# A change to a kernel

A Trainium2 kernel in raw Bass. Each change is traced through the code before it is run; then its result is given, and at the end why.

## The inputs

The reference program's inputs, by name, type and shape:

~~~text
L0_attn_data: float32 [4, 512, 512]
L0_attn_mask: int32 [512, 512]
L0_attn_weight: float32 [512, 512]
L0_attn_bias: float32 [512]
L0_ffn_c1_w: float32 [16, 512]
L0_ffn_c2_w: float32 [1792, 16]
L0_ffn_w1: float32 [1792, 512]
L0_ffn_w2t: float32 [1792, 512]
L1_attn_Wqkv: float32 [512, 384]
L1_attn_bqkv: float32 [384]
L1_attn_Wo: float32 [128, 512]
L1_attn_bo: float32 [512]
L1_ffn_base_w: float32 [512, 512]
L1_ffn_base_b: float32 [512]
L1_ffn_A: float32 [64, 512]
L1_ffn_B: float32 [16, 512, 64]
L1_ffn_router_w: float32 [16, 512]
~~~

## The kernel

This version passes the check below. Parts that the changes do not touch are left out, as marked.

~~~python
from contextlib import ExitStack
import concourse.bass as bass
import numpy as np
from concourse import mybir
P = 128
BANK = 512
ALU = mybir.AluOpType
ACT = mybir.ActivationFunctionType
AX = mybir.AxisListType
F32 = mybir.dt.float32
F32R = mybir.dt.float32r
BF16 = mybir.dt.bfloat16
I32 = mybir.dt.int32
# ... lines 14 to 33 left out
):
    B, S, D = x_in.shape
    IT = w1.shape[0]
    INTER = IT * P
    RANK = c2_w.shape[0]
    DH = wo.shape[0]
    E = experts
    R = a_w.shape[2] - E
    SEG = 32
    KD = D // P
# ... lines 44 to 50 stand in the diff
    EPS = 1e-5
    QK_SCALE = float(DH) ** -0.5
    Q = P // 4
    assert D == BANK and S == BANK and DH == P and RANK <= Q and E <= Q and R * 2 == P and IT % 2 == 0
    x_rows = x_in.rearrange("b (t p) d -> b p t d", p=P)
    out_rows = out.rearrange("b (t p) d -> b p t d", p=P)
    mid = nc.dram_tensor("mid_state", (B, S, D), F32, kind="Internal").ap()
    mid_rows = mid.rearrange("b (t p) d -> b p t d", p=P)
    ctx = ExitStack()
    with ctx:
        def sem(name):
            return ctx.enter_context(nc.semaphore(name))
        class Span:
            def __init__(self, start):
                self.start = self.end = start
            def take(self, name, shape, dt=F32):
                t = nc.alloc_sbuf_tensor_at(name, shape, dt, offset=self.end)
                size = int(np.prod(shape[1:])) * mybir.dt.size(dt)
                self.end += -(-size // 32) * 32
                return t
        def raw_at(name, shape, offset):
# ... lines 72 to 83 stand in the diff
        xT_hi = both.take("xT_hi", [P, KD, S], F32R)
        xT_lo = both.take("xT_lo", [P, KD, S], F32R)
        bn = both.take("bn", [P, TT, 6])
        mean_var = both.take("mean_var", [P, TT, 2])
        rstd = both.take("rstd", [P, TT])
        bias_a = both.take("bias_a", [P, D])
        bias_b = both.take("bias_b", [P, D])
        bqkv_col = both.take("bqkv_col", [P, 3])
        comb = both.take("comb", [P, TT, 2 * Q])
# ... lines 93 to 104 left out
        c1_nat = span_c.take("c1_nat", [P, KD, RANK])
# ... lines 106 to 109 left out
        ws_hi = span_s.take("ws_hi", [P, KD, D], F32R)
        ws_raw = raw_at("ws_raw", [P, KD, D], span_s.end)
        ws_lo = span_s.take("ws_lo", [P, KD, D], F32R)
# ... lines 113 to 122 left out
        w1_raw = raw_at("w1_raw", [P, IT, KD, P], span_1l.end)
# ... lines 124 to 148 left out
        assert next_1h.end <= span_1h.end and next_1l.end <= span_1l.end
        assert next_2h.end <= span_2h.end and next_2l.end <= span_2l.end
        span_t = Span(span_2l.end)
        c2_stack = span_t.take("c2_stack", [P, INTER], F32R)
        t_stack = span_t.take("t_stack", [P, S], F32R)
        eq = span_t.take("eq", [P, BANK], BF16)
        first = span_t.take("first", [P, 2, TT, S], BF16)
# ... lines 156 to 165 stand in the diff
        qk_hi = rest_t.take("qk_hi", [P, 2, S], F32R)
        qk_lo = rest_t.take("qk_lo", [P, 2, S], F32R)
# ... lines 168 to 178 stand in the diff
        ld_c1 = sem("ld_c1")
        ld_c2 = sem("ld_c2")
        ld_mask = sem("ld_mask")
        ld_ws0 = sem("ld_ws0")
        ld_w1 = [sem(f"ld_w1_{i}") for i in range(IT)]
# ... lines 184 to 193 left out
        c2_zero = sem("c2_zero")
        c2_hi = sem("c2_hi")
        c2_split = sem("c2_split")
        ws_hi_done = sem("ws_hi_done")
        ws_split = sem("ws_split")
# ... lines 199 to 202 left out
        mask_sum = sem("mask_sum")
        mask_cnt = sem("mask_cnt")
        mask_on = sem("mask_on")
        ws0_masked = sem("ws0_masked")
# ... lines 207 to 213 stand in the diff
        xT_done = sem("xT_done")
        t_done = sem("t_done")
# ... lines 216 to 218 left out
        s0_read = sem("s0_read")
        s_biased = sem("s_biased")
        sel_done = sem("sel_done")
        seg_max = sem("seg_max")
        sel_eq = sem("sel_eq")
        sel_count = sem("sel_count")
        turns = sem("turns")
        ld_first = [sem(f"ld_first_{tt}") for tt in range(TT)]
        up_done = sem("up_done")
        relu_done = sem("relu_done")
        h_masked = sem("h_masked")
        h_hi_done = sem("h_hi_done")
        h_split = sem("h_split")
# ... lines 232 to 287 left out
        def transpose_rows(pe, g, tt, l1=False):
            pe.wait_ge(xn_ready, g * TT + tt + 1)
            for k in range(KD):
                last = nc.tensor.transpose(rows_bank(g, tt, l1)[:, k * P:(k + 1) * P],
                                           x_tile[:, tt, k * P:(k + 1) * P], ident[:])
            last.then_inc(xT_tr, 1)
        def rows_hi(act, g, tt, l1=False):
            act.wait_ge(xT_tr, g * TT + tt + 1)
            nc.scalar.activation(xT_hi[:, :, tt * P:(tt + 1) * P],
                                 rows_bank(g, tt, l1)[:].rearrange("p (k t) -> p k t", k=KD), ACT.Copy).then_inc(xT_hi_done, 1)
        def rows_lo(dve, g, tt, l1=False):
            dve.wait_ge(xT_hi_done, g * TT + tt + 1)
            cols = slice(tt * P, (tt + 1) * P)
            nc.vector.tensor_tensor(xT_lo[:, :, cols], rows_bank(g, tt, l1)[:].rearrange("p (k t) -> p k t", k=KD),
                                    xT_hi[:, :, cols].bitcast(F32), ALU.subtract).then_inc(xT_done, 1)
        def rows_stats(dve, g, tt):
# ... lines 304 to 323 stand in the diff
        def gate_sum(gp, g, tt):
            if tt == 0:
                gp.wait_ge(ld_res, g * 16 + 16)
            gp.wait_ge(s_free, g * TT + tt + 1 + TT)
            nc.gpsimd.tensor_tensor(g_tile[:, tt, :], g_tile[:, tt, :], x_res[:, tt, :], ALU.add).then_inc(rows_done, 1)
# ... lines 329 to 331 left out
        def half(i):
            return slice(i * D // 2, (i + 1) * D // 2)
# ... lines 334 to 340 stand in the diff
                last = nc.tensor.matmul(dst, a, b, start=(start and n == 0), stop=(stop and n == len(mms) - 1))
            return last
# ... lines 343 to 356 stand in the diff
        sc = [banks[4], banks[5]]
        tr = [banks[6], banks[7]]
        NROUTE = 19
# ... lines 360 to 382 stand in the diff
                sp.dma_start(bqkv_col[:], bqkv.rearrange("(j p) -> p j", p=P)).then_inc(ld_l1_small, 16)
# ... lines 384 to 389 stand in the diff
                    sp.dma_start(wqkv_raw[:], wqkv).then_inc(ld_wqkv, 16)
                    sp.dma_start(a_raw[:], a_w).then_inc(ld_wqkv, 16)
                    sp.wait_ge(s_biased, CH * TT)
                    sp.dma_start(bias_a[:], bo.rearrange("(a n) -> a n", a=1).to_broadcast([P, D])).then_inc(ld_bo, 16)
                    sp.wait_ge(up_done, (CH - 1) * IT + KD + 1)
                    sp.dma_start(base_raw[:], base_w).then_inc(ld_base, 16)
                    sp.dma_start(wo_raw[:], wo).then_inc(ld_base, 16)
                    for i in range(2):
                        part = slice(i * KE // 2, (i + 1) * KE // 2)
# ... lines 399 to 409 left out
            def chunk(c, source):
# ... lines 411 to 421 left out
                else:
                    for i in range(2):
                        sp.wait_ge(end_done, i + 1)
                        sp.dma_start(out_rows[c][:, TT - 1, half(i)], g_tile[:, TT - 1, half(i)]).then_inc(st_out, 16)
                    sp.wait_ge(st_out, CH * TT * 16 + 16)
            with sp.Fori(0, CH - 1) as c:
                chunk(c, mid_rows[c + 1])
# ... lines 429 to 444 stand in the diff
            def w2_rest(it):
                gp.wait_ge(w2_hi, it + 1)
                nc.gpsimd.tensor_tensor(w2_lo_t[:, it, :], w2_raw[:, it, :], w2_hi_t[:, it, :].bitcast(F32),
                                        ALU.subtract).then_inc(w2_lo, 1)
# ... lines 449 to 457 left out
            def head(c):
                for tt in range(TT):
                    gp.wait_ge(s0_read, c * TT + tt + 1)
                    nc.gpsimd.tensor_tensor(s_tile[:, tt, :], s_tile[:, tt, :], bias_a[:], ALU.add).then_inc(s_biased, 1)
            def next_layer():
                gp.wait_ge(t_done, CH)
                gp.memset(pick_raw[:], 0.0).then_inc(pick_ready, 1)
                for q in range(2):
                    gp.wait_ge(pick_ready, q + 1)
                    sq = pick_raw[:].rearrange("e k (h r) -> e k h r", r=R)
                    gp.affine_select(out=sq, in_=sq, compare_op=ALU.not_equal, fill=1.0, base=-q * Q,
                                     pattern=[[-EPT, KE], [-1, EPT], [0, R]], channel_multiplier=1).then_inc(pick_ready, 1)
# ... lines 470 to 490 left out
            def body(c, last):
                if last:
                    next_layer()
                rows_rstd(gp, c + 1)
                if last:
                    next_b()
                gp.wait_ge(s_biased, c * TT + TT)
                for tt in range(TT):
                    gate_product(gp, c, tt)
                for tt in range(TT):
                    gate_sum(gp, c, tt)
# ... lines 502 to 519 left out
        def _(act):
            def t_round(c):
                act.wait_ge(t_done, c + 1)
                nc.scalar.activation(t_stack[:], sels[0][:], ACT.Copy).then_inc(t_hi, 1)
            def s_read(c, tt):
                act.wait_ge(s0_done, c * TT + tt + 1)
                act.wait_ge(s_free, c * TT + tt + 1)
                nc.scalar.activation(s_tile[:, tt, :], s_bank(c, tt)[:], ACT.Copy, scale=0.5).then_inc(s0_read, 1)
# ... lines 528 to 543 stand in the diff
            def w2_round(it):
                act.wait_ge(ld_w2[it], 16)
                nc.scalar.activation(w2_hi_t[:, it, :], w2_raw[:, it, :], ACT.Copy).then_inc(w2_hi, 1)
            def next_layer(it):
                if it == 4:
                    act.wait_ge(ld_wqkv, 2 * 16)
                    nc.scalar.activation(wqkv_hi[:], wqkv_raw[:], ACT.Copy).then_inc(wqkv_hi_done, 1)
                    nc.scalar.activation(a_hi[:], a_raw[:], ACT.Copy).then_inc(wqkv_hi_done, 1)
                if it == KD + 3:
                    act.wait_ge(ld_base, 2 * 16)
                    for k in range(2):
                        nc.scalar.activation(base_hi[:, k, :], base_raw[:, k, :], ACT.Copy).then_inc(base_hi_done, 1)
                if it == KD + 4:
                    for k in range(2, KD):
                        nc.scalar.activation(base_hi[:, k, :], base_raw[:, k, :], ACT.Copy).then_inc(base_hi_done, 1)
                    nc.scalar.activation(wo_hi[:], wo_raw[:], ACT.Copy).then_inc(base_hi_done, 1)
                if it >= IT - 4:
                    i = it - (IT - 4)
# ... lines 562 to 600 stand in the diff
                    t_round(c + 1)
                act.wait_ge(down_done, c * IT + IT)
# ... lines 603 to 627 stand in the diff
                nc.scalar.activation(probs[:, tt, :], sc[tt % 2][:], ACT.Exp, bias=s_neg[:, tt:tt + 1], scale=QK_SCALE,
                                     accum_out=p_sum[:, tt:tt + 1]).then_inc(exp_done, 1)
            def prods_hi(c, kt):
                act.wait_ge(prod_done, c * KE + kt + 1)
                nc.scalar.activation(prod_hi[:, kt, :], prod[:, kt % 3, :], ACT.Copy).then_inc(prod_hi_done, 1)
# ... lines 633 to 638 left out
            def chunk(c, is_first, last):
# ... lines 640 to 681 left out
                else:
                    for i in range(2):
                        act.wait_ge(end_g, i + 1)
                        nc.scalar.activation(probs[:, TT - 1, half(i)], g_tile[:, TT - 1, half(i)], ACT.Tanh,
# ... lines 686 to 688 left out
                chunk(c, False, False)
# ... lines 690 to 727 stand in the diff
                nc.vector.tensor_tensor(part, c2_f[2 * Q:3 * Q, C2_PARTS[i]], part.bitcast(F32),
                                        ALU.subtract).then_inc(c2_split, 1)
            def t_rest(c):
                dve.wait_ge(t_hi, c + 1)
                nc.vector.tensor_tensor(t_stack[Q:2 * Q, :], sels[0][Q:2 * Q, :], t_stack[Q:2 * Q, :].bitcast(F32),
                                        ALU.subtract).then_inc(t_split, 1)
            def select(c, p, tt):
                select_largest(c, p, tt)
                select_count(c, p, tt)
            def select_largest(c, p, tt):
                n = p * TT + tt
                segs = PW[p] // SEG
                got = sels[n % 2][:, 0:PW[p]].rearrange("p (s n) -> p s n", n=SEG)
                dve.wait_ge(sel_done, c * NSEL + n + 1)
                nc.vector.reduce_max(seg_top[:, 0:segs], got, AX.X).then_inc(seg_max, 1)
                dve.wait_ge(seg_max, c * NSEL + n + 1)
                nc.vector.tensor_tensor(eq[:, 0:PW[p]].rearrange("p (s n) -> p s n", n=SEG), got,
                                        seg_top[:, 0:segs, None].to_broadcast([P, segs, SEG]),
                                        ALU.is_equal).then_inc(sel_eq, 1)
            def select_count(c, p, tt):
                n = p * TT + tt
                dve.wait_ge(sel_eq, c * NSEL + n + 1)
                turned = c * PIECES + p
                if not (isinstance(turned, int) and turned == 0):
                    dve.wait_ge(ld_first[tt], turned * 16)
                nc.vector.tensor_tensor_scan(counts[:, tt, 0:PW[p]], restart[:, 0:PW[p]], eq[:, 0:PW[p]], 0.0,
                                             ALU.mult, ALU.add).then_inc(sel_count, 1)
# ... lines 755 to 769 stand in the diff
                            rows_lo(dve, c + 1, tt)
                    if IT - 8 <= it < IT - 4:
# ... lines 772 to 788 stand in the diff
                    t_rest(c + 1)
                for tt in range(TT):
                    dve.wait_ge(tanh_done, c * TT + tt + 1)
                    nc.vector.scalar_tensor_tensor(g_tile[:, tt, :], g_tile[:, tt, :], 1.0, acc[tt][:],
# ... lines 793 to 819 stand in the diff
                steps = [0]
# ... lines 821 to 902 left out
            def chunk(c, is_first, last):
# ... lines 904 to 933 left out
                for tt in range(TT):
# ... lines 935 to 937 left out
                    if tt == TT - 1 and last:
# ... lines 939 to 942 left out
                    silu(c, tt)
                    if tt == 0 and not last:
                        for t in range(TT):
# ... lines 946 to 952 stand in the diff
                chunk(c, False, False)
            chunk(CH - 1, False, True)
        @block.tensor
        def _(pe):
            def rank_product():
                for k in range(KD):
                    for x in (xT_hi, xT_lo):
# ... lines 960 to 967 stand in the diff
            def select(c, p, tt):
                n = p * TT + tt
                if n == 0:
                    pe.wait_ge(t_split, c + 1)
# ... lines 972 to 982 stand in the diff
                                      for k in range(KD)]).then_inc(up_done, 1)
            def down_product(it, tts):
                pe.wait_ge(w2_lo, it + 1)
                for tt in tts:
                    last = three(acc[tt][:], [(h_hi[:, it % 2, rows(tt)], h_lo[:, it % 2, rows(tt)],
# ... lines 988 to 1009 stand in the diff
                pe.wait_ge(relu_done, c * IT + IT - 1)
                transpose_rows(pe, c + 1, 2)
                pe.wait_ge(relu_done, c * IT + IT)
                transpose_rows(pe, c + 1, 3)
                pe.wait_ge(h_split, c * IT + IT - 1)
                down_product(IT - 2, range(TT)).then_inc(down_done, 1)
                pe.wait_ge(h_split, c * IT + IT)
                down_product(IT - 1, range(0, 2))
                if not last:
# ... lines 1019 to 1043 stand in the diff
                body(c, False, False)
                head(c + 1)
            body(CH - 1, False, True)
# ... lines 1047 to 1057 left out
            def base(c, tt, k0=0, k1=KD):
# ... lines 1059 to 1062 left out
            def lora(c, tt, k0, k1):
                pe.wait_ge(prod_split, c * KE + k1)
                last = three(y[tt % 2][:], [(prod_hi[:, k, rows(tt)], prod_lo[:, k, rows(tt)], b_hi[:, k, :], b_lo[:, k, :])
# ... lines 1066 to 1184 left out
def kernel(**inputs):
    import concourse.bacc as bacc
    from concourse.bass_utils import run_bass_kernel_spmd
    x, w1, w2 = (np.asarray(inputs[n]) for n in ("L0_attn_data", "L0_ffn_w1", "L0_ffn_w2t"))
    D = x.shape[-1]
    KD, IT = D // P, w1.shape[0] // P
# ... lines 1191 to 1193 left out
    E, _, R = lora_b.shape
# ... lines 1195 to 1224 left out
~~~

## The check

Each version is built for the chip and then run in the instruction-level simulator with its race detector on. The run must end, and the outputs must be finite and agree with the reference within bounds. A version can fail by a data race, a semaphore race, a deadlock, NaN or inf, wrong values, a read of memory that it has not written, or a refusal by the build. The simulator fills memory that was never written with NaN and refuses most reads of bytes that still belong to an earlier tile.

## Change 1, to the kernel above

~~~diff
--- before.py
+++ after.py
@@ -44,7 +44,10 @@
     TT = S // P
     CH = B
     PIECES = -(-INTER // BANK)
-    PW = [min(BANK, INTER - p * BANK) for p in range(PIECES)]
+    PW = [INTER - BANK * (PIECES - 1)] + [BANK] * (PIECES - 1)
+    PO = [sum(PW[:p]) for p in range(PIECES)]
+    AT = [(p, j) for p in range(PIECES) for j in range(PW[p] // P)]
+    NEXT = [(p, tt) for p in range(1, PIECES) for tt in range(S // P)][2:]
     KE = E * R // P
     EPT = P // R
     SCALING = 32.0 / 64.0
@@ -72,12 +75,11 @@
             return nc.alloc_sbuf_tensor_at(name, shape, F32, offset=offset)
         both = Span(-(-nc.sbuf_base // 64) * 64)
         ident = both.take("ident", [P, P])
-        ident_bf = both.take("ident_bf", [P, P], BF16)
         restart = both.take("restart", [P, BANK], BF16)
         restart_e = both.take("restart_e", [P, TT * E])
         neg_half = both.take("neg_half", [P, TT])
-        eps = both.take("eps", [P, TT])
         x_tile = both.take("x_tile", [P, TT, D])
+        x_res_at = both.end
         x_res = both.take("x_res", [P, TT, D])
         s_tile = both.take("s_tile", [P, TT, D])
         g_tile = both.take("g_tile", [P, TT, D])
@@ -156,10 +158,9 @@
         counts = span_t.take("counts", [P, TT, BANK], BF16)
         seg_top = span_t.take("seg_top", [P, BANK // SEG])
         h = span_t.take("h", [P, 2, S])
-        before_h = Span(span_t.end)
         h_hi = span_t.take("h_hi", [P, 2, S], F32R)
         h_lo = span_t.take("h_lo", [P, 2, S], F32R)
-        mask_nat = before_h.take("mask_nat", [P, KD, D], I32)
+        mask_nat = nc.alloc_sbuf_tensor_at("mask_nat", [P, KD, D], I32, offset=x_res_at)
         rest_t = Span(span_2l.end)
         probs = rest_t.take("probs", [P, TT, S])
         qkv = rest_t.take("qkv", [P, 3, S])
@@ -168,11 +169,15 @@
         v_hi = rest_t.take("v_hi", [P, TT, DH], F32R)
         v_lo = rest_t.take("v_lo", [P, TT, DH], F32R)
         prod = rest_t.take("prod", [P, 3, S])
-        assert max(span_t.end, before_h.end, rest_t.end) <= nc.sbuf_usable_end
+        assert max(span_t.end, rest_t.end) <= nc.sbuf_usable_end
         banks = [ctx.enter_context(nc.psum_tensor(f"bank{i}", [P, BANK], F32)) for i in range(8)]
-        consts_gp = sem("consts_gp")
-        consts_dve = sem("consts_dve")
-        ld_x_first = sem("ld_x_first")
+        ident_in = sem("ident_in")
+        neg_half_in = sem("neg_half_in")
+        restart_in = sem("restart_in")
+        restart_e_in = sem("restart_e_in")
+        seg_in = sem("seg_in")
+        comb_in = sem("comb_in")
+        ld_x_first = [sem(f"ld_x_first_{tt}") for tt in range(TT - 1)]
         ld_x = sem("ld_x")
         ld_res = sem("ld_res")
         st_rows = sem("st_rows")
@@ -207,7 +212,8 @@
         half_bias = sem("half_bias")
         stats_in = sem("stats_in")
         stats = sem("stats")
-        rstd_step = sem("rstd_step")
+        var_eps = sem("var_eps")
+        rstd_done = sem("rstd_done")
         xn_ready = sem("xn_ready")
         xT_tr = sem("xT_tr")
         xT_hi_done = sem("xT_hi_done")
@@ -304,20 +310,38 @@
             if tt == 0:
                 dve.wait_ge(ld_x, g * 16 + 16)
             nc.vector.bn_stats(bn[:, tt, :], x_tile[:, tt, :]).then_inc(stats_in, 1)
-        def rows_moments():
+        def rows_moments(dve, g):
             for tt in range(TT):
-                last = nc.vector.bn_aggr(mean_var[:, tt, :], bn[:, tt, :])
-            last.then_inc(stats, 1)
+                nc.vector.bn_aggr(mean_var[:, tt, :], bn[:, tt, :]).then_inc(stats, 1)
+            dve.wait_ge(stats, g * TT + TT)
+            nc.vector.tensor_scalar(mean_var[:, :, 1], mean_var[:, :, 1], EPS, None, ALU.add).then_inc(var_eps, 1)
         def rows_rstd(gp, g):
-            gp.wait_ge(stats, g + 1)
-            nc.gpsimd.tensor_tensor(rstd[:], mean_var[:, :, 1], eps[:], ALU.add).then_inc(rstd_step, 1)
-            gp.wait_ge(rstd_step, g * 2 + 1)
-            nc.gpsimd.tensor_tensor(rstd[:], rstd[:], neg_half[:], ALU.pow).then_inc(rstd_step, 1)
-        def rows_norm(dve, g, tts=range(TT)):
-            dve.wait_ge(rstd_step, g * 2 + 2)
-            for tt in tts:
-                nc.vector.tensor_scalar(x_tile[:, tt, :], x_tile[:, tt, :], mean_var[:, tt, 0:1],
-                                        rstd[:, tt:tt + 1], ALU.subtract, ALU.mult).then_inc(xn_ready, 1)
+            gp.wait_ge(var_eps, TT + g)
+            nc.gpsimd.tensor_tensor(rstd[:], mean_var[:, :, 1], neg_half[:], ALU.pow).then_inc(rstd_done, 1)
+        def first_rstd(gp, tt):
+            gp.wait_ge(var_eps, tt + 1)
+            nc.gpsimd.tensor_tensor(rstd[:, tt:tt + 1], mean_var[:, tt, 1:2], neg_half[:, tt:tt + 1], ALU.pow)\
+                .then_inc(rstd_done, 1)
+        def rows_norm(dve, g):
+            dve.wait_ge(rstd_done, TT + g)
+            for tt in range(TT):
+                rows_scale(tt)
+        def rows_scale(tt):
+            nc.vector.tensor_scalar(x_tile[:, tt, :], x_tile[:, tt, :], mean_var[:, tt, 0:1],
+                                    rstd[:, tt:tt + 1], ALU.subtract, ALU.mult).then_inc(xn_ready, 1)
+        def first_rows(dve):
+            for tt in range(TT + 1):
+                if tt < TT:
+                    dve.wait_ge(ld_x if tt == TT - 1 else ld_x_first[tt], 16)
+                    nc.vector.bn_stats(bn[:, tt, :], x_tile[:, tt, :]).then_inc(stats_in, 1)
+                    dve.wait_ge(stats_in, tt + 1)
+                    nc.vector.bn_aggr(mean_var[:, tt, :], bn[:, tt, :]).then_inc(stats, 1)
+                    dve.wait_ge(stats, tt + 1)
+                    nc.vector.tensor_scalar(mean_var[:, tt, 1:2], mean_var[:, tt, 1:2], EPS, None, ALU.add)\
+                        .then_inc(var_eps, 1)
+                if tt:
+                    dve.wait_ge(rstd_done, tt)
+                    rows_scale(tt - 1)
         def gate_product(gp, g, tt):
             gp.wait_ge(silu_done, g * TT + tt + 1)
             nc.gpsimd.tensor_tensor(g_tile[:, tt, :], g_tile[:, tt, :], s_tile[:, tt, :], ALU.mult).then_inc(s_free, 1)
@@ -334,7 +358,7 @@
         def rows(tt):
             return slice(tt * P, (tt + 1) * P)
         def s_bank(c, tt):
-            return acc[tt] if isinstance(c, int) and c == 0 else up[tt % 2]
+            return up[1 - tt % 2] if isinstance(c, int) and c == 0 else up[tt % 2]
         def three(dst, pairs, start=True, stop=True):
             mms = [(a, b) for ah, al, bh, bl in pairs for a, b in ((ah, bh), (ah, bl), (al, bh))]
             for n, (a, b) in enumerate(mms):
@@ -343,14 +367,18 @@
         seg_ones = g_tile[:, 0, 0:P]
         row_cnt = g_tile[:, 0, P:2 * P]
         on = g_tile[:, 0, 2 * P:3 * P]
-        c2_f = first[:].bitcast(F32).rearrange("p a t n -> p (a t n)")[:, 0:INTER]
-        C2_PARTS = [slice(0, BANK), slice(BANK, INTER)]
+        c2_f = s_tile[:].rearrange("p t d -> p (t d)")[:, 0:INTER]
+        C2_PARTS = [slice(0, PW[0]), slice(PW[0], INTER)]
         up = [banks[0], banks[1]]
         acc = [banks[2 + tt] for tt in range(TT)]
         sels = [banks[6], banks[7]]
-        mask_bank = banks[5]
+        warm_bank = banks[5]
         NSEL = PIECES * TT
         MB = D // SEG
+        WARM = 14
+        WS_AT = (5, 6)
+        MASK_N = TT * NEXT[WS_AT[0] - 1][0] + NEXT[WS_AT[0] - 1][1]
+        S_AT = (9, 11)
         logits = qkv[R:R + E, 2, :]
         pj = [banks[0], banks[1]]
         y = [banks[2], banks[3]]
@@ -360,23 +388,21 @@
         block = ctx.enter_context(nc.Block())
         @block.sync
         def _(sp):
-            for q in range(2):
-                sp.dma_start(x_tile[:, 2 * q:2 * q + 2, :], x_rows[0][:, 2 * q:2 * q + 2, :])\
-                    .then_inc(ld_x if q else ld_x_first, 16)
-                if q == 0:
-                    sp.dma_start(c1_nat[:], c1_w).then_inc(ld_c1, 16)
-            sp.dma_start(mask_nat[:], mask).then_inc(ld_mask, 16)
+            for tt in range(TT):
+                sp.dma_start(x_tile[:, tt, :], x_rows[0][:, tt, :]).then_inc(ld_x if tt == TT - 1 else ld_x_first[tt], 16)
+            sp.dma_start(c1_nat[:], c1_w).then_inc(ld_c1, 16)
+            for it in range(2):
+                sp.dma_start(w1_raw[:, it], w1[it]).then_inc(ld_w1[it], 16)
             sp.wait_ge(c2_zero, 1)
             for q in range(4):
                 sp.dma_start(c2_f[q * Q:q * Q + RANK, :], c2_w).then_inc(ld_c2, 16)
-            sp.dma_start(w1_raw[:, 0], w1[0]).then_inc(ld_w1[0], 16)
-            sp.dma_start(ws_raw[:], w_s0).then_inc(ld_ws0, 16)
-            sp.dma_start(w1_raw[:, 1], w1[1]).then_inc(ld_w1[1], 16)
             for it in range(2, IT + 2):
                 if it < IT:
                     sp.dma_start(w1_raw[:, it], w1[it]).then_inc(ld_w1[it], 16)
                 sp.dma_start(w2_raw[:, it - 2], w2[it - 2]).then_inc(ld_w2[it - 2], 16)
                 if it == 4:
+                    sp.dma_start(mask_nat[:], mask).then_inc(ld_mask, 16)
+                    sp.dma_start(ws_raw[:], w_s0).then_inc(ld_ws0, 16)
                     sp.dma_start(bias_a[:], b_s0.rearrange("(a n) -> a n", a=1).to_broadcast([P, D])).then_inc(ld_bias, 16)
             sp.dma_start(bias_b[:], base_b.rearrange("(a n) -> a n", a=1).to_broadcast([P, D])).then_inc(ld_l1_small, 16)
             with nc.allow_non_contiguous_dma(reason="three short columns"):
@@ -384,6 +410,7 @@
             def chunk(c, source, last):
                 sp.wait_ge(xT_tr, c * TT + TT)
                 sp.dma_start(x_tile[:], source).then_inc(ld_x, 16)
+                sp.wait_ge(mask_sum, 1)
                 sp.dma_start(x_res[:], x_rows[c]).then_inc(ld_res, 16)
                 if last:
                     sp.wait_ge(s0_done, CH * TT)
@@ -429,16 +456,21 @@
             chunk(CH - 1, None)
         @block.gpsimd
         def _(gp):
-            gp.memset(ident[:], 0.0).then_inc(consts_gp, 1)
-            gp.memset(ident_bf[:], 0.0).then_inc(consts_gp, 1)
-            gp.memset(neg_half[:], -0.5).then_inc(consts_gp, 1)
-            gp.memset(eps[:], EPS).then_inc(consts_gp, 1)
-            gp.wait_ge(consts_gp, 4)
-            for m in (ident, ident_bf):
-                gp.affine_select(out=m[:], in_=m[:], compare_op=ALU.not_equal, fill=1.0, base=0,
-                                 pattern=[[-1, P]], channel_multiplier=1).then_inc(consts_gp, 1)
+            gp.memset(ident[:], 0.0).then_inc(ident_in, 1)
+            gp.wait_ge(ident_in, 1)
+            gp.affine_select(out=ident[:], in_=ident[:], compare_op=ALU.not_equal, fill=1.0, base=0,
+                             pattern=[[-1, P]], channel_multiplier=1).then_inc(ident_in, 1)
+            gp.memset(neg_half[:], -0.5).then_inc(neg_half_in, 1)
+            gp.memset(c2_f, 0.0).then_inc(c2_zero, 1)
+            gp.wait_ge(neg_half_in, 1)
+            first_rstd(gp, 0)
+            gp.memset(restart_e[:], 2.0).then_inc(restart_e_in, 1)
+            gp.memset(comb[:], 0.0).then_inc(comb_in, 1)
+            gp.wait_ge(restart_e_in, 1)
+            gp.memset(restart_e[:].rearrange("p (s n) -> p s n", n=E)[:, :, 0:1], 0.0).then_inc(restart_e_in, 1)
             gp.sem_inc(s_free, TT)
-            rows_rstd(gp, 0)
+            for tt in range(1, TT):
+                first_rstd(gp, tt)
             def w1_rest(it):
                 gp.wait_ge(w1_hi, it + 1)
                 nc.gpsimd.tensor_tensor(w1_lo_t[:, it], w1_raw[:, it], w1_hi_t[:, it].bitcast(F32), ALU.subtract).then_inc(w1_lo, 1)
@@ -528,16 +560,27 @@
             def turn_counts(c, p, tt):
                 act.wait_ge(sel_count, c * NSEL + p * TT + tt + 1)
                 if p >= 2:
-                    act.wait_ge(h_masked, c * IT + 4 * (p - 1))
+                    act.wait_ge(h_masked, c * IT + PO[p - 1] // P)
                 elif not (isinstance(c, int) and c == 0):
                     act.wait_ge(h_masked, c * IT)
                 act.sem_inc(turns, 1)
                 act.dma_start_transpose(first[:, p % 2, 0:PW[p] // P, rows(tt)], counts[:, tt, 0:PW[p]])\
                     .then_inc(ld_first[tt], 16)
             def head(c):
-                for tt in range(TT):
+                for tt in range(2):
                     s_read(c, tt)
-                    turn_counts(c, 0, tt)
+                    turn_counts(c, 0, 2 * tt)
+                    turn_counts(c, 0, 2 * tt + 1)
+                for tt in range(2, TT):
+                    s_read(c, tt)
+                turn_counts(c, 1, 0)
+                turn_counts(c, 1, 1)
+                relu(c, 0)
+            def relu(c, it):
+                act.wait_ge(up_done, c * IT + it + 1)
+                if it >= 2:
+                    act.wait_ge(h_split, c * IT + it - 1)
+                nc.scalar.activation(h[:, it % 2, :], up[it % 2][:], ACT.Relu).then_inc(relu_done, 1)
             def w1_round(it):
                 act.wait_ge(ld_w1[it], 16)
                 nc.scalar.activation(w1_hi_t[:, it], w1_raw[:, it], ACT.Copy).then_inc(w1_hi, 1)
@@ -562,39 +605,23 @@
                     act.wait_ge(ld_b[i // 2], 16)
                     for k in range(2 * i, 2 * i + 2):
                         nc.scalar.activation(b_hi[:, k, :], b_raw[:, k, :], ACT.Copy).then_inc(b_hi_done, 1)
-            def body(c, first, last):
+            def body(c, begun, last):
                 for it in range(IT):
-                    act.wait_ge(up_done, c * IT + it + 1)
-                    if it >= 2:
-                        act.wait_ge(h_split, c * IT + it - 1)
-                    nc.scalar.activation(h[:, it % 2, :], up[it % 2][:], ACT.Relu).then_inc(relu_done, 1)
-                    if it == 1:
-                        turn_counts(c, 1, 0)
-                    if first:
-                        if it == 0:
-                            for k in range(KD):
-                                act.wait_ge(ws0_masked, k + 1)
-                                nc.scalar.activation(ws_hi[:, k, :], ws_raw[:, k, :], ACT.Copy).then_inc(ws_hi_done, 1)
-                            w1_round(2)
-                            w2_round(0)
-                            w1_round(3)
-                            w2_round(1)
-                            head(c)
-                        if it + 4 < IT:
-                            w1_round(it + 4)
-                        if it + 2 < IT:
-                            w2_round(it + 2)
-                    if last:
-                        next_layer(it)
                     if it == IT - 1:
                         for tt in range(2):
                             rows_hi(act, c + 1, tt)
+                    elif it + 1 >= begun:
+                        relu(c, it + 1)
+                    if last:
+                        next_layer(it)
                     act.wait_ge(h_masked, c * IT + it + 1)
                     if it >= 2:
                         act.wait_ge(down_done, c * IT + it - 1)
                     nc.scalar.activation(h_hi[:, it % 2, :], h[:, it % 2, :], ACT.Copy).then_inc(h_hi_done, 1)
-                    if 0 < it < 4 * (PIECES - 1):
-                        turn_counts(c, it // 4 + 1, it % 4)
+                    if begun == 2:
+                        first_chunk(it)
+                    elif it < len(NEXT):
+                        turn_counts(c, *NEXT[it])
                 for tt in range(2, TT):
                     rows_hi(act, c + 1, tt)
                 if not last:
@@ -603,25 +630,57 @@
                 act.wait_ge(g_free, c + 1)
                 for tt in range(TT):
                     nc.scalar.activation(g_tile[:, tt, :], acc[tt][:], ACT.Tanh, scale=0.5).then_inc(tanh_done, 1)
+            def first_chunk(it):
+                if it < 2:
+                    turn_counts(0, 1, 2 * it)
+                    w1_round(it + 4)
+                    w2_round(it + 1)
+                    turn_counts(0, 1, 2 * it + 1)
+                    return
+                if it < len(NEXT):
+                    turn_counts(0, *NEXT[it])
+                if it + 4 < IT:
+                    w1_round(it + 4)
+                if it + 1 < IT:
+                    w2_round(it + 1)
+                if it in WS_AT:
+                    for k in range(2):
+                        k += 2 * (it - WS_AT[0])
+                        act.wait_ge(ws0_masked, k + 1)
+                        nc.scalar.activation(ws_hi[:, k, :], ws_raw[:, k, :], ACT.Copy).then_inc(ws_hi_done, 1)
+                if it + 2 in S_AT:
+                    for tt in range(2):
+                        s_read(0, 2 * S_AT.index(it + 2) + tt)
             act.wait_ge(ld_c1, 16)
             act.wait_ge(c1_zero, 1)
             for q in range(4):
                 last_hi = nc.scalar.activation(c1_stack[:, :, q * Q:q * Q + RANK], c1_nat[:], ACT.Copy)
             last_hi.then_inc(c1_hi, 1)
-            for tt in range(TT):
-                rows_hi(act, 0, tt)
+            rows_hi(act, 0, 0)
+            rows_hi(act, 0, 1)
             w1_round(0)
+            rows_hi(act, 0, 2)
+            rows_hi(act, 0, 3)
+            w1_round(1)
             act.wait_ge(ld_c2, 4 * 16)
             nc.scalar.activation(c2_stack[:, C2_PARTS[0]], c2_f[:, C2_PARTS[0]], ACT.Copy).then_inc(c2_hi, 1)
             t_round(0)
-            w1_round(1)
+            w1_round(2)
             nc.scalar.activation(c2_stack[:, C2_PARTS[1]], c2_f[:, C2_PARTS[1]], ACT.Copy).then_inc(c2_hi, 1)
-            body(0, True, False)
+            relu(0, 0)
+            turn_counts(0, 0, 0)
+            turn_counts(0, 0, 1)
+            w1_round(3)
+            relu(0, 1)
+            turn_counts(0, 0, 2)
+            turn_counts(0, 0, 3)
+            w2_round(0)
+            body(0, 2, False)
             head(1)
             with act.Fori(1, CH - 1) as c:
-                body(c, False, False)
+                body(c, 1, False)
                 head(c + 1)
-            body(CH - 1, False, True)
+            body(CH - 1, 1, True)
             def probs_exp(c, tt):
                 act.wait_ge(neg_max, c * TT + tt + 1)
                 act.wait_ge(silu_done, (c + CH - 1) * TT + tt + 1)
@@ -690,38 +749,43 @@
             chunk(CH - 1, False, True)
         @block.vector
         def _(dve):
-            nc.vector.memset(restart[:], 2.0).then_inc(consts_dve, 1)
-            nc.vector.memset(restart_e[:], 2.0).then_inc(consts_dve, 1)
-            nc.vector.memset(c2_f, 0.0).then_inc(c2_zero, 1)
             nc.vector.memset(c1_stack[:].bitcast(F32), 0.0).then_inc(c1_zero, 1)
-            nc.vector.memset(seg_ones, 0.0).then_inc(consts_dve, 1)
-            nc.vector.memset(comb[:], 0.0).then_inc(consts_dve, 1)
-            dve.wait_ge(consts_dve, 4)
-            nc.vector.memset(restart[:].rearrange("p (s n) -> p s n", n=SEG)[:, :, 0:1], 0.0).then_inc(consts_dve, 1)
-            nc.vector.memset(restart_e[:].rearrange("p (s n) -> p s n", n=E)[:, :, 0:1], 0.0).then_inc(consts_dve, 1)
-            for q in range(4):
-                nc.vector.memset(g_tile[q * Q:(q + 1) * Q, 0, q * Q:(q + 1) * Q], 1.0).then_inc(consts_dve, 1)
+            nc.vector.memset(restart[:], 2.0).then_inc(restart_in, 1)
+            dve.wait_ge(restart_in, 1)
+            nc.vector.memset(restart[:].rearrange("p (s n) -> p s n", n=SEG)[:, :, 0:1], 0.0).then_inc(restart_in, 1)
             dve.sem_inc(y_read, TT)
             dve.sem_inc(o_read, TT)
+            first_rows(dve)
             dve.wait_ge(c1_hi, 1)
             lo_rows = c1_stack[:, :, 3 * Q:3 * Q + RANK]
             nc.vector.tensor_tensor(lo_rows, c1_nat[:], lo_rows.bitcast(F32), ALU.subtract).then_inc(c1_split, 1)
-            dve.wait_ge(ld_x_first, 16)
-            for tt in range(2):
-                nc.vector.bn_stats(bn[:, tt, :], x_tile[:, tt, :]).then_inc(stats_in, 1)
-            dve.wait_ge(ld_x, 16)
-            for tt in range(2, TT):
-                nc.vector.bn_stats(bn[:, tt, :], x_tile[:, tt, :]).then_inc(stats_in, 1)
-            dve.wait_ge(stats_in, TT)
-            rows_moments()
-            rows_norm(dve, 0)
             for tt in range(TT):
                 rows_lo(dve, 0, tt)
-            dve.wait_ge(ld_mask, 16)
-            dve.wait_ge(consts_dve, 10)
-            with nc.allow_low_precision(reason="counts of ones"):
-                nc.vector.reduce_sum(row_cnt[:, 0:KD * MB].rearrange("p (k n) -> p k n", k=KD),
-                                     mask_nat[:].rearrange("p k (n s) -> p k n s", s=SEG), AX.X).then_inc(mask_sum, 1)
+            nc.vector.memset(seg_ones, 0.0).then_inc(seg_in, 1)
+            dve.wait_ge(seg_in, 1)
+            for q in range(4):
+                nc.vector.memset(g_tile[q * Q:(q + 1) * Q, 0, q * Q:(q + 1) * Q], 1.0).then_inc(seg_in, 1)
+            def mask_counts():
+                dve.wait_ge(ld_mask, 16)
+                with nc.allow_low_precision(reason="counts of ones"):
+                    nc.vector.reduce_sum(row_cnt[:, 0:KD * MB].rearrange("p (k n) -> p k n", k=KD),
+                                         mask_nat[:].rearrange("p k (n s) -> p k n s", s=SEG), AX.X).then_inc(mask_sum, 1)
+            def mask_switch():
+                dve.wait_ge(mask_cnt, 1)
+                nc.vector.tensor_scalar(on[:, 0:KD * MB], sels[MASK_N % 2][:, 0:KD * MB], 0.0, None, ALU.is_gt)\
+                    .then_inc(mask_on, 1)
+            def mask_ws(ks):
+                dve.wait_ge(mask_on, 1)
+                dve.wait_ge(ld_ws0, 16)
+                for k in ks:
+                    part = ws_raw[:, k, :].rearrange("p (n s) -> p n s", s=SEG)
+                    nc.vector.tensor_tensor(part, part, on[:, k * MB:(k + 1) * MB][:, :, None].to_broadcast([P, MB, SEG]),
+                                            ALU.mult).then_inc(ws0_masked, 1)
+            def ws_rest(ks):
+                for k in ks:
+                    dve.wait_ge(ws_hi_done, k + 1)
+                    nc.vector.tensor_tensor(ws_lo[:, k, :], ws_raw[:, k, :], ws_hi[:, k, :].bitcast(F32),
+                                            ALU.subtract).then_inc(ws_split, 1)
             def c2_rest(i):
                 dve.wait_ge(c2_hi, i + 1)
                 part = c2_stack[2 * Q:3 * Q, C2_PARTS[i]]
@@ -755,15 +819,17 @@
             def head(c):
                 for tt in range(TT):
                     select(c, 0, tt)
-            def body(c, last):
+                for tt in range(2):
+                    select(c, 1, tt)
+            def body(c, opening, last):
                 for it in range(IT):
-                    if 0 < it < 4 * (PIECES - 1):
-                        select(c, it // 4 + 1, it % 4)
+                    todo = [(1, 2 * it), (1, 2 * it + 1)] if opening and it < 2 else NEXT[it:it + 1]
                     dve.wait_ge(relu_done, c * IT + it + 1)
-                    if it % 4 == 0:
+                    p, j = AT[it]
+                    if j == 0:
                         for tt in range(TT):
-                            dve.wait_ge(ld_first[tt], (c * PIECES + it // 4 + 1) * 16)
-                    nc.vector.scalar_tensor_tensor(h[:, it % 2, :], first[:, it // 4 % 2, it % 4, :], 1.0, h[:, it % 2, :],
+                            dve.wait_ge(ld_first[tt], (c * PIECES + p + 1) * 16)
+                    nc.vector.scalar_tensor_tensor(h[:, it % 2, :], first[:, p % 2, j, :], 1.0, h[:, it % 2, :],
                                                    ALU.is_equal, ALU.mult).then_inc(h_masked, 1)
                     if it == IT - 1:
                         for tt in range(2):
@@ -772,17 +838,30 @@
                         rows_stats(dve, c + 1, it - (IT - 8))
                     if it == IT - 4:
                         dve.wait_ge(stats_in, (c + 1) * TT + TT)
-                    if it == 0:
-                        select_largest(c, 1, 0)
+                    if opening and it == WS_AT[0] - 1:
+                        mask_switch()
+                    if todo:
+                        select_largest(c, *todo[0])
                     dve.wait_ge(h_hi_done, c * IT + it + 1)
                     nc.vector.tensor_tensor(h_lo[:, it % 2, :], h[:, it % 2, :], h_hi[:, it % 2, :].bitcast(F32),
                                             ALU.subtract).then_inc(h_split, 1)
-                    if it == 0:
-                        select_count(c, 1, 0)
+                    if todo:
+                        select_count(c, *todo[0])
+                    if todo[1:]:
+                        select(c, *todo[1])
                     if it == IT - 4:
-                        rows_moments()
+                        rows_moments(dve, c + 1)
                     if it == IT - 2:
                         rows_norm(dve, c + 1)
+                    if opening:
+                        if it == WS_AT[0] - 2:
+                            mask_counts()
+                        if it == WS_AT[0] - 1:
+                            mask_ws(range(0, 2))
+                        if it == WS_AT[0]:
+                            mask_ws(range(2, 4))
+                        if it in (WS_AT[0] + 1, WS_AT[0] + 2):
+                            ws_rest(range(2 * (it - WS_AT[0] - 1), 2 * (it - WS_AT[0] - 1) + 2))
                 for tt in range(2, TT):
                     rows_lo(dve, c + 1, tt)
                 if not last:
@@ -793,27 +872,15 @@
                                                    ALU.add, ALU.mult).then_inc(silu_done, 1)
             c2_rest(0)
             t_rest(0)
-            dve.wait_ge(mask_cnt, 1)
-            nc.vector.tensor_scalar(on[:, 0:KD * MB], mask_bank[:, 0:KD * MB], 0.0, None, ALU.is_gt).then_inc(mask_on, 1)
-            dve.wait_ge(mask_on, 1)
-            dve.wait_ge(ld_ws0, 16)
-            for k in range(KD):
-                part = ws_raw[:, k, :].rearrange("p (n s) -> p n s", s=SEG)
-                nc.vector.tensor_tensor(part, part, on[:, k * MB:(k + 1) * MB][:, :, None].to_broadcast([P, MB, SEG]),
-                                        ALU.mult).then_inc(ws0_masked, 1)
+            for tt in range(TT):
+                select(0, 0, tt)
             c2_rest(1)
-            for k in range(KD):
-                dve.wait_ge(ws_hi_done, k + 1)
-                nc.vector.tensor_tensor(ws_lo[:, k, :], ws_raw[:, k, :], ws_hi[:, k, :].bitcast(F32),
-                                        ALU.subtract).then_inc(ws_split, 1)
-            dve.wait_ge(c2_split, 2)
-            head(0)
-            body(0, False)
+            body(0, True, False)
             head(1)
             with dve.Fori(1, CH - 1) as c:
-                body(c, False)
+                body(c, False, False)
                 head(c + 1)
-            body(CH - 1, True)
+            body(CH - 1, False, True)
             def wide(a):
                 return a[:, :, None].to_broadcast([P, TT, E])
             def route(c):
@@ -946,7 +1013,7 @@
                             rows_stats(dve, c + CH + 1, t)
                         dve.wait_ge(stats_in, (c + CH + 1) * TT + TT)
                     if tt == 1 and not last:
-                        rows_moments()
+                        rows_moments(dve, c + CH + 1)
                         rows_norm(dve, c + CH + 1)
             chunk(0, True, False)
             with dve.Fori(1, CH - 1) as c:
@@ -960,8 +1027,11 @@
                         last = nc.tensor.matmul(sels[0][:], c1_stack[:, k, :], x[:, k, :], start=(k == 0 and x is xT_hi),
                                                 stop=(k == KD - 1 and x is xT_lo))
                 last.then_inc(t_done, 1)
-            def s_product(c, tt, early=False):
-                if not early and tt >= 2:
+            def s_product(c, tt):
+                if isinstance(c, int) and c == 0:
+                    pe.wait_ge(ws_split, KD)
+                    pe.wait_ge(relu_done, S_AT[tt // 2] - 1 + tt % 2)
+                elif tt >= 2:
                     pe.wait_ge(s0_read, c * TT + tt - 1)
                 three(s_bank(c, tt)[:], [(xT_hi[:, k, rows(tt)], xT_lo[:, k, rows(tt)], ws_hi[:, k, :], ws_lo[:, k, :])
                                       for k in range(KD)]).then_inc(s0_done, 1)
@@ -972,11 +1042,11 @@
                 elif n >= 2:
                     pe.wait_ge(sel_eq, c * NSEL + n - 1)
                 nc.tensor.matmul(sels[n % 2][:, 0:PW[p]], t_stack[:, rows(tt)],
-                                 c2_stack[:, p * BANK:p * BANK + PW[p]], start=True, stop=True).then_inc(sel_done, 1)
-            def up_product(c, it, early=False):
+                                 c2_stack[:, PO[p]:PO[p] + PW[p]], start=True, stop=True).then_inc(sel_done, 1)
+            def up_product(c, it):
                 if it >= 2:
                     pe.wait_ge(relu_done, c * IT + it - 1)
-                elif not early:
+                elif not (isinstance(c, int) and c == 0):
                     pe.wait_ge(s0_read, c * TT + TT - 1 + it)
                 pe.wait_ge(w1_lo, it + 1)
                 three(up[it % 2][:], [(w1_hi_t[:, it, k, :], w1_lo_t[:, it, k, :], xT_hi[:, k, :], xT_lo[:, k, :])
@@ -988,22 +1058,54 @@
                                                w2_hi_t[:, it, :], w2_lo_t[:, it, :])], start=(it == 0), stop=(it == IT - 1))
                 return last
             def head(c):
-                for tt in range(TT):
-                    select(c, 0, tt)
-                    s_product(c, tt)
+                select(c, 0, 0)
+                select(c, 0, 1)
+                s_product(c, 0)
+                select(c, 0, 2)
+                select(c, 0, 3)
+                s_product(c, 1)
+                select(c, 1, 0)
+                select(c, 1, 1)
+                s_product(c, 2)
+                s_product(c, 3)
+                up_product(c, 0)
+            def first_chunk(it):
+                if it == 1:
+                    select(0, 0, 2)
+                    select(0, 0, 3)
+                elif it < 4:
+                    if it == 2:
+                        pe.wait_ge(c2_split, 2)
+                    select(0, 1, 2 * (it - 2))
+                    select(0, 1, 2 * (it - 2) + 1)
+                elif it <= len(NEXT):
+                    if it - 1 == WS_AT[0] - 1:
+                        pe.wait_ge(seg_in, 5)
+                        pe.wait_ge(mask_sum, 1)
+                        pe.wait_ge(sel_eq, MASK_N - 1)
+                        nc.tensor.matmul(sels[MASK_N % 2][:, 0:KD * MB], seg_ones, row_cnt[:, 0:KD * MB],
+                                         start=True, stop=True).then_inc(mask_cnt, 1)
+                        pe.wait_ge(mask_on, 1)
+                    select(0, *NEXT[it - 1])
             def body(c, first, last):
-                if not first:
-                    up_product(c, 0)
                 for it in range(1, IT):
-                    if not (first and it == 1):
-                        up_product(c, it)
-                    if (it - 1) // 4 + 1 < PIECES:
-                        select(c, (it - 1) // 4 + 1, (it - 1) % 4)
+                    if first and it in S_AT:
+                        s_product(0, 2 * S_AT.index(it))
+                        s_product(0, 2 * S_AT.index(it) + 1)
+                    if first and it - 1 in S_AT:
+                        pe.wait_ge(s0_read, 2 * S_AT.index(it - 1) + 2)
+                    elif first and it in S_AT:
+                        pe.wait_ge(s0_read, 2 * S_AT.index(it) + 1)
+                    up_product(c, it)
+                    if first:
+                        first_chunk(it)
+                    elif it <= len(NEXT):
+                        select(c, *NEXT[it - 1])
                     if it >= 2:
                         pe.wait_ge(h_split, c * IT + it - 1)
-                        if first and it == 2:
-                            pe.wait_ge(s0_read, TT)
                         down_product(it - 2, range(TT)).then_inc(down_done, 1)
+                        if first and it == 3:
+                            select(0, *NEXT[2])
                 pe.wait_ge(sel_eq, c * NSEL + NSEL)
                 for tt in range(2):
                     transpose_rows(pe, c + 1, tt)
@@ -1019,25 +1121,19 @@
                     pe.wait_ge(xT_done, (c + 1) * TT + TT)
                     rank_product()
                 down_product(IT - 1, range(2, TT)).then_inc(down_done, 1)
-            pe.wait_ge(consts_gp, 6)
+            pe.wait_ge(restart_in, 2)
+            for _ in range(WARM):
+                nc.tensor.matmul(warm_bank[:], restart[:, 0:P], restart[:], start=True, stop=True)
+            pe.wait_ge(ident_in, 2)
             for tt in range(TT):
                 transpose_rows(pe, 0, tt)
             pe.wait_ge(c1_split, 1)
             pe.wait_ge(xT_done, TT)
             rank_product()
-            pe.wait_ge(mask_sum, 1)
-            nc.tensor.matmul(mask_bank[:, 0:KD * MB], seg_ones, row_cnt[:, 0:KD * MB],
-                             start=True, stop=True).then_inc(mask_cnt, 1)
-            up_product(0, 0, True)
+            up_product(0, 0)
             pe.wait_ge(c2_split, 1)
             select(0, 0, 0)
-            up_product(0, 1, True)
-            pe.wait_ge(ws_split, KD)
-            for tt in range(TT):
-                s_product(0, tt, True)
-                if tt < TT - 1:
-                    select(0, 0, tt + 1)
-            pe.wait_ge(c2_split, 2)
+            select(0, 0, 1)
             body(0, True, False)
             head(1)
             with pe.Fori(1, CH - 1) as c:
~~~

### Trace

1. Hunks in order.
   - Pieces: `PW` now has the short piece first; new `PO`, `AT`, `NEXT`.
   - SBUF: `ident_bf` and `eps` go; `mask_nat` moves from the `h_hi` area to `x_res_at`; `c2_f` moves from `first` to `s_tile`.
   - Semaphores: the two `consts` semaphores split into six; `ld_x_first` becomes a list; `var_eps` and `rstd_done` are new.
   - Norm: EPS is added on the Vector engine; `first_rows` and `first_rstd` work row tile by row tile.
   - PSUM: `s_bank(0, tt)` becomes `up[1 - tt % 2]`; the mask matmul uses `sels[MASK_N % 2]`; warm matmuls use bank 5.
   - SP: load order, plus a wait on `mask_sum`. ACT, DVE and PE: chunk 0 is rescheduled, and later heads take piece 1's first two selects, `up_product(c, 0)` and `relu(c, 0)`.

2. Sizes. `S_AT = (9, 11)` and the `s0_read` wait at it=12 need IT of at least 13. IT is even and `c2_f` holds at most 2048 columns, so IT is 14 or 16. For IT=14, `PW=[256,512,512,512]`, `PO=[0,256,768,1280]`, and AT gives piece 0 to it 0-1, piece 1 to 2-5, piece 2 to 6-9 and piece 3 to 10-13. NEXT has ten entries, (1,2) to (3,3). NEXT[4]=(2,2), so MASK_N=10 and the bank is `sels[0]`. For IT=16 all pieces are 512, and piece p starts at it=4p. `mask_nat` is 4·512·4 = 8192 bytes, exactly `x_res`. SBUF shrinks.

3. Is `mask_nat` overwritten by the residual load? `sp.wait_ge(mask_sum, 1)` stands before the `x_res` DMA, and `mask_sum` comes from the reduction that reads it. SP issued the mask load earlier, so no cycle arises. Closed.

4. `c2_f` in `s_tile`. Pool zeroes it, SP waits on `c2_zero`, and ACT waits on `ld_c2` 64. The first rival write is `s_read(0,0)`. It waits on `s0_done`, which PE produces at it=9, after PE waited on `c2_split` 2 at it=2. Both `c2_rest` reads precede that, and both follow the ACT reads through `c2_hi`. Closed. `C2_PARTS[0]` is 0:PW[0], exactly the columns that `select(0,0,*)` reads after `c2_split` 1.

5. Start-up. PE waits on `restart_in` 2 for the warm matmuls, which are bf16, 128×512, into one bank. Nobody reads bank 5 before `acc[3]` starts with `start=(it == 0)`. Does DVE read `restart` with no wait for its second memset? DVE waits only on `restart_in` 1, but PE waits on 2 before the transposes, ACT's `rows_hi` waits on those, and `rows_lo` waits on `xT_hi_done` before any scan. Ordered.

6. `comb_in` has no printed wait, and `restart_e_in` is waited on only by Pool, up to 1. Their readers come in layer 1, `restart_e`'s on DVE and `comb`'s on PE. Pool issues those memsets before `first_rstd` 1 to 3, whose `rstd_done` DVE waits on. The Trainium skill warns that consecutive Pool instructions do not synchronise different Q7 cores. Here each later completion needs all eight cores, and each core takes its share of instructions in order. DVE's wait therefore covers the memsets. This closes with a small residue over how the detector models it.

7. Norm counts. `first_rows` brings `stats`, `var_eps` and `rstd_done` to 4 each. For g=1, `rows_moments` waits on `stats` 8 = 1·4+4, `var_eps` becomes 5 = TT+1, Pool waits on TT+g = 5, and `rows_norm` waits on `rstd_done` 5. For general g each grows by one, with `stats` by four. The in-place EPS add waits on `stats`. `first_rstd(tt)` writes another column than the one `rows_scale(tt-1)` reads. `neg_half` is waited on by `neg_half_in`. Closed.

8. Chunk 0, first trips. Before the body, ACT does `relu(0,0)`, turns of (0,0) and (0,1), `w1_round(3)`, `relu(0,1)`, the other two turns and `w2_round(0)`. PE does up 0, selects n=0,1, then at it=1 up 1 and n=2,3. `relu(0,1)` needs up 1, which needs `w1_lo` 2; available. PE it=2: up 2 needs `relu_done` 1; then `c2_split` 2, n=4 (`sel_eq` 3), n=5 (`sel_eq` 4), then `h_split` 1. DVE it=0 needs `sel_done` 5 before `h_split` 1, and PE issues n=4 before that wait. ACT it=0 issues its h_hi before `turn_counts(0,1,0)`, so `select_count` is not blocked. Closed.

9. Middle selects. PE it=3 issues n=6,7 before its `h_split` 2 wait, and n=8 after down. DVE it=1 takes n=6,7, and it=2 takes n=8. PE it=4 issues n=9 (`sel_eq` 8), and DVE takes it at it=3. The sequence has no gap or repeat. Turns: piece 2 waits on `h_masked` 2 and piece 3 on 6, exactly the trips that used the same half of `first`. Each scan waits on `ld_first[tt]` at turned·16 before reusing `counts`, so only one transpose per tt is in flight.

10. Mask matmul. PE it=5 waits on `seg_in` 5, `mask_sum` (DVE, end of it=3) and `sel_eq` 9, so n=8 has left `sels[0]`. It then waits on `mask_on` before n=10 overwrites that bank. DVE runs `mask_switch` at it=4 before `select_largest` of n=10. Could DVE block PE before it=5? At it=4 the last count PE needs from DVE is `h_split` 3, given at DVE it=2. No cycle. DVE masks k=0,1 at the end of it=4 and k=2,3 at it=5; ACT rounds them at it=5 and 6; `ws_rest` runs at 6 and 7.

11. S products. PE it=9: tt=0 to `up[1]` after `relu_done` 8 (relu 7 used that bank), tt=1 to `up[0]` after 9. ACT it=7 does `relu(0,8)`, then `s_read` of both; `relu_done` 9 is therefore given before it waits on `s0_done`. `ws_split` 4 comes from DVE it=7, which needs `h_hi_done` 8 and n=13, both issued earlier. Up 9 into `up[1]` waits on `s0_read` 1; up 10 waits on 2. PE it=11 uses relu 10 and 11, ACT it=9 gives relu index 10 first, and up 11 and 12 wait on `s0_read` 3 and 4. No two engines share a bank.

12. Does Pool block? Lines holding its order of `w1_rest`, `w2_rest` and `head(0)` are left out. If `head(0)` stood before the later weight splits, the late `s_read` would stall; the printed lines do not show that. With the usual w1(it), w2(it-2) order, ACT supplies `w2_round(it+1)` at it, so every split is fed in time, and `rows_rstd(1)` follows before DVE needs it at it=12.

13. Later chunks. PE head runs n=0..5 with s_products between; tt=2 waits on `s0_read` +1, `up_product(c,0)` on +3 and up 1 on +4. ACT head reads s 0,1 between turns, then 2,3, then turns (1,0),(1,1), then `relu(c,0)`. DVE head handles the same six selects; body takes NEXT[it]. `relu(c,0)` overwrites `h[0]` after the earlier chunk's `down_done` wait. At it=IT-1 ACT runs `rows_hi` in place of a relu, as relu IT-1 ran one trip earlier. Last trip: PE's `sel_eq` NSEL is met by n=15 at DVE it=9 (IT=14).

14. Weighing. No fault follows from the printed lines. The riskiest new access is the S products in the `up` banks during chunk 0, closed by `pe.wait_ge(relu_done, S_AT[tt // 2] - 1 + tt % 2)` together with the `s0_read` waits before up 9 to 12. The residue is Pool's unseen order (a hang) and the unwaited `comb_in`. The forecast is a pass.

Verdict before the run: it passes the check (chance of passing: 77 in 100).

### Result

The version passed the check. It also gave the right result on a Trainium2 chip.

## Why change 1 passed

A near version failed with a data race:

~~~text
RaceCondition: Serialization hazard (Pool instruction with Q7 core 2 writing SBUF partitions 32-47 then Pool instruction with Q7 core 0 writing SBUF partitions 32-47): the earlier instruction is Pool instruction #13 and engine Pool is only synchronized with Pool instructions through #11 when the current instruction issues; two Q7 cores both reading, or both writing, the same 16 SBUF partitions at the same time can corrupt data and hang the Pool engine (seen on trn2 hardware). Make the Pool engine wait for the earlier instruction's completion before it issues the current one.
Earlier instruction:
[cut]
~~~

From that version to this one (the hunks that bear on the fault; 3 others are left out):

~~~diff
--- before.py
+++ after.py
@@ -466,10 +465,6 @@
             gp.wait_ge(neg_half_in, 1)
             first_rstd(gp, 0)
-            gp.memset(seg_ones, 0.0).then_inc(seg_in, 1)
             gp.memset(restart_e[:], 2.0).then_inc(restart_e_in, 1)
             gp.memset(comb[:], 0.0).then_inc(comb_in, 1)
-            gp.wait_ge(seg_in, 1)
-            for q in range(4):
-                gp.memset(g_tile[q * Q:(q + 1) * Q, 0, q * Q:(q + 1) * Q], 1.0).then_inc(seg_in, 1)
             gp.wait_ge(restart_e_in, 1)
             gp.memset(restart_e[:].rearrange("p (s n) -> p s n", n=E)[:, :, 0:1], 0.0).then_inc(restart_e_in, 1)
@@ -767,7 +762,10 @@
             for tt in range(TT):
                 rows_lo(dve, 0, tt)
+            nc.vector.memset(seg_ones, 0.0).then_inc(seg_in, 1)
+            dve.wait_ge(seg_in, 1)
+            for q in range(4):
+                nc.vector.memset(g_tile[q * Q:(q + 1) * Q, 0, q * Q:(q + 1) * Q], 1.0).then_inc(seg_in, 1)
             def mask_counts():
                 dve.wait_ge(ld_mask, 16)
-                dve.wait_ge(seg_in, 5)
                 with nc.allow_low_precision(reason="counts of ones"):
                     nc.vector.reduce_sum(row_cnt[:, 0:KD * MB].rearrange("p (k n) -> p k n", k=KD),
@@ -1080,4 +1081,5 @@
                 elif it <= len(NEXT):
                     if it - 1 == WS_AT[0] - 1:
+                        pe.wait_ge(seg_in, 5)
                         pe.wait_ge(mask_sum, 1)
                         pe.wait_ge(sel_eq, MASK_N - 1)
~~~

The easiest place to break is Pool's start-up block. In the printed code, `memset(comb[:], 0.0)` and `memset(restart_e[:], 2.0)` go to Pool with nothing waiting between them. That is safe while each operand starts at partition 0, because Q7 core k then has the same 16 partitions every time.

The near version also ran `gp.memset(g_tile[q * Q:(q + 1) * Q, 0, q * Q:(q + 1) * Q], 1.0)` on Pool, after only `gp.wait_ge(seg_in, 1)`. Q is 32, so for q=1 core 0 writes partitions 32-47, where core 2 of a memset from partition 0 may still be writing. The message names that pair of cores and says Pool was synchronized through #11 while #13 was outstanding. Likely #11 is the `seg_ones` memset, #13 the `comb` memset, and the later instruction q=1; the printed part does not name them. The deciding rule comes from the message.

Here those blocks are `nc.vector.memset(g_tile[...], 1.0)`, after `dve.wait_ge(seg_in, 1)`, and the matmul follows `pe.wait_ge(seg_in, 5)` (1 + 4 increments). Pool's start-up operands all start at partition 0. The kernel before the change also had these memsets on the Vector engine, as well as `comb`.

The trace in hindsight. The forecast was right. Step 6 came nearest: it holds that each core takes its share in order, which covers instructions with one start partition. The trace never asked which engine writes the `seg_ones` blocks at partitions 32, 64 and 96, the placement that failed in the near version; step 10 only uses their count of 5. Steps 8 to 11 recount correctly. Step 12 rested on Pool's left-out order and guessed the usual one; the pass settles that it does not hang. The pass also settles step 6's residue over `comb_in` for this detector.

To carry over. When memsets move to Pool, compare the start partitions of neighbouring Pool operands that are both written, or both read: one starting at 32 puts core 0 on partitions that core 2 has in an operand starting at 0, so it needs a wait or an explicit drain that covers every earlier such instruction still outstanding.
